# A change to a kernel

A Trainium2 kernel in raw Bass for eight cores. Each change is traced through the code before it is run; then its result is given, and at the end why.

## The inputs

From the reference program:

~~~python
kernel_name = 'mk_recurrent_d2_jaxref_1024_1cded3'
~~~

The reference program's inputs, by name, type and shape, before any split over the cores:

~~~text
L0_attn_x: float32 [8, 2048, 1024]
L0_attn_Wq: float32 [16, 64, 1024]
L0_attn_bq: float32 [16, 64]
L0_attn_Wk: float32 [16, 64, 1024]
L0_attn_bk: float32 [16, 64]
L0_attn_Wv: float32 [16, 64, 1024]
L0_attn_bv: float32 [16, 64]
L0_ffn_w_gate: float32 [2816, 1024]
L0_ffn_w_up: float32 [2816, 1024]
L0_ffn_w_down: float32 [1024, 2816]
L1_attn_norm_w: float32 [1024]
L1_attn_A_w: float32 [1024, 1024]
L1_attn_A_b: float32 [1024]
L1_attn_B_w: float32 [1024, 1024]
L1_attn_C_w: float32 [1024, 1024]
L1_attn_D_w: float32 [1024, 1024]
L1_attn_out_w: float32 [1024, 1024]
L1_attn_out_b: float32 [1024]
L1_ffn_norm_weight: float32 [1024]
L1_ffn_gate_w: float32 [8, 1024]
L1_ffn_w1: float32 [8, 2048, 1024]
L1_ffn_b1: float32 [8, 2048]
L1_ffn_w2: float32 [8, 1024, 2048]
L1_ffn_b2: float32 [8, 1024]
~~~

## The kernel

This version passes the check below. Parts that the changes do not touch are left out, as marked.

~~~python
import numpy as np
import ml_dtypes
import concourse.bass as bass
import concourse.mybir as mybir
from concourse.bass_types import AP
from concourse.bass_utils import run_bass_kernel_spmd
F32 = mybir.dt.float32
BF16 = mybir.dt.bfloat16
I32 = mybir.dt.int32
U16 = mybir.dt.uint16
AF = mybir.ActivationFunctionType
ALU = mybir.AluOpType
AX = mybir.AxisListType
B, S, D = 8, 2048, 1024
NT = S // 128
ND = D // 128
H, HD = 16, 64
NP = H // 2
FFN_I = 2816
MOE_H = 2048
NE = 8
class _NullInst:
    def then_inc(self, *a, **k):
        return self
class _NullEng:
    def __getattr__(self, name):
        def f(*a, **k):
            return _NullInst()
        return f
class Ctr:
    def __init__(self, handle):
        self.h = handle
        self.v = 0
    def bump(self, n=1):
        self.v += n
        return self.v
class Prog:
    def __init__(self, which, eng, sems):
        null = _NullEng()
        self.which = which
        self.te = eng if which == "tensor" else null
        self.ve = eng if which == "vector" else null
        self.se = eng if which == "scalar" else null
        self.gp = eng if which == "gpsimd" else null
        self.sy = eng if which == "sync" else null
        self.eng = eng
        for name, h in sems.items():
            setattr(self, name, Ctr(h))
        for g, n in SEM_GROUPS.items():
            setattr(self, g, [getattr(self, f"{g}{i}") for i in range(n)])
def run_block(nc, sems, narrative):
    with nc.Block() as block:
        @block.sync
        def _(e):
            narrative(Prog("sync", e, sems))
        @block.gpsimd
        def _(e):
            narrative(Prog("gpsimd", e, sems))
        @block.tensor
        def _(e):
            narrative(Prog("tensor", e, sems))
        @block.vector
        def _(e):
            narrative(Prog("vector", e, sems))
        @block.scalar
        def _(e):
            narrative(Prog("scalar", e, sems))
def alloc_sems(nc, names):
    return {n: nc.semaphore(n).__enter__() for n in names}
SEM_NAMES = ["sx0", "sx1", "sw0", "sw1", "sw2", "sw3", "gw0", "gw1", "gw2",
             "gw3", "gpd", "sac", "sb2", "ted", "ved", "sed", "std0", "std1",
             "stx0", "stx1", "pod", "scs", "zfs", "tal"]
SEM_GROUPS = {"rings": 8, "wfs": 3, "xts": 8, "xrs": 3, "b2s": 2, "oss": 2, "gas": 4,
              "fin": 4, "xld": 4, "xtr": 4, "rowl": 3, "qbo": 3, "wqk": 2,
              "wvl": 1, "cst": 2, "sot": 2, "wdt": 1, "sld": 1, "xml": 1, "x1o": 1,
              "nwl": 1, "zst": 1, "tst": 1, "zld": 4, "wfl": 4, "owl": 2, "x2l": 4}
SEM_NAMES += [f"{g}{i}" for g, n in SEM_GROUPS.items() for i in range(n)]
class _NSWrap:
    def __init__(self, nc, pfx):
        self._nc = nc
        self._pfx = pfx
    def alloc_sbuf_tensor(self, name, shape, dtype, **kw):
        return self._nc.alloc_sbuf_tensor(self._pfx + name, shape, dtype, **kw)
    def alloc_sbuf_tensor_at(self, name, shape, dtype, **kw):
        return self._nc.alloc_sbuf_tensor_at(self._pfx + name, shape, dtype, **kw)
    def __getattr__(self, a):
        return getattr(self._nc, a)
def phase_barrier(p):
    ctrs = [getattr(p, n) for n in SEM_NAMES]
    for eng in (p.te, p.ve, p.se, p.gp, p.sy):
        for c in ctrs:
            if c.v > 0:
                eng.wait_ge(c.h, c.v)
def strided_ap(t, offset, dims):
    base = t[:].ap[0]
    return AP(t[:].tensor, t[:].offset + offset, [list(base)] + [list(d) for d in dims])
def done_by(inst, ctr, n=1):
    inst.then_inc(ctr.h, n)
    return (ctr, ctr.bump(n))
def after(eng, *tokens):
    for t in tokens:
        if t is not None:
            eng.wait_ge(t[0].h, t[1])
def make_shared(nc, base):
    at = [(base + 31) // 32 * 32]
    sh = {}
    for name, rows, cols, dtype, size in (
            ("ident", 128, 128, BF16, 2), ("identf", 128, 128, F32, 4),
            ("maskd", 128, 128, BF16, 2), ("ones", 128, 128, BF16, 2),
            ("tri", 128, 128, BF16, 2), ("bqs", 128, 8, F32, 4), ("bks", 128, 8, F32, 4),
            ("rs", 128, 8, F32, 4), ("bst", 128, 48, F32, 4), ("mv", 128, 2 * NT, F32, 4),
            ("rstd", 128, NT, F32, 4), ("c0", 128, NT, F32, 4), ("kon", 128, 8, F32, 4),
            ("bm", 128, 64, F32, 4), ("rc", 128, 64, F32, 4),
            ("mv1", 128, 2 * NT, F32, 4), ("rstd1", 128, NT, F32, 4),
            ("c01", 128, NT, F32, 4), ("rq", 128, NT, F32, 4), ("nn", 128, 8, F32, 4),
            ("cf", 128, 8, F32, 4), ("b1s", 128, 128, F32, 4), ("abs", 128, 8, F32, 4),
            ("nwa", 128, 8, F32, 4), ("nw2a", 128, 8, F32, 4),
            ("gwf", 128, ND * NE, F32, 4), ("gws", 128, ND * NE, BF16, 2),
            ("rcs", 128, 2 * NE, F32, 4), ("zcol", 128, 1, F32, 4),
            ("wt1", 128, NT, F32, 4), ("wt2", 128, NT, F32, 4), ("ps1", 128, NT, I32, 4),
            ("ps2", 128, NT, I32, 4), ("cnt", 128, 1, F32, 4), ("flag", 128, 1, I32, 4)):
        sh[name] = nc.alloc_sbuf_tensor_at("s_" + name, [rows, cols], dtype, offset=at[0])
        at[0] += (cols * size + 31) // 32 * 32
    wa = at[0]
    sh["zT"] = nc.alloc_sbuf_tensor_at("s_zT", [128, ND * S], BF16, offset=wa)
    return sh, wa
def make_l0(nc, dram, pq, sh, wa, pfx="a_"):
    x_h = dram["x"]
    s_h = dram["s0"]
    x1_h = dram["x1"]
    gu_h = dram["wgu"]
    wd_h = dram["wd_flat"]
    wp_h = dram["wd_pre"]
    wp_ = wp_h.ap()
    wd2 = AP(wp_.tensor, wp_.offset, [[FFN_I, D], [1, FFN_I]])
    KB = 1024
    def place(name, shape, dtype, off):
        return nc.alloc_sbuf_tensor_at(pfx + name, shape, dtype, offset=off)
    ident, identf, maskd, ones = sh["ident"], sh["identf"], sh["maskd"], sh["ones"]
    bqs, bks, rs, bst = sh["bqs"], sh["bks"], sh["rs"], sh["bst"]
    mv, rstd, c0, kon = sh["mv"], sh["rstd"], sh["c0"], sh["kon"]
    bm, rc = sh["bm"], sh["rc"]
    mv1, rstd1, c01, rq, nn, cf = (sh["mv1"], sh["rstd1"], sh["c01"], sh["rq"], sh["nn"],
                                   sh["cf"])
    xa = wa + 88 * KB
    ta = xa + 44 * KB
    wgu = place("wgu", [128, 45056], BF16, wa)
    xt = [place(f"xt{i}", [128, D], F32, wa + (48 + 4 * i) * KB) for i in range(4)]
    xnb = [place(f"xnb{i}", [128, D], BF16, wa + (64 + 2 * i) * KB) for i in range(4)]
    xnT = place("xnT", [128, ND * S], BF16, xa)
    wqk = [place(f"wqk{i}", [128, 2 * D], BF16, xa + (32 + 4 * i) * KB) for i in range(2)]
    wv = place("wv", [128, 2 * D], BF16, xa + 40 * KB)
    wdT = place("wdT", [128, 22 * D], BF16, xa)
    qT = [place(f"qT{i}", [128, S], BF16, ta + 4 * i * KB) for i in range(2)]
    kT = [place(f"kT{i}", [128, S], BF16, ta + (8 + 4 * i) * KB) for i in range(2)]
    vb = ta + 16 * KB
    vs = [place(f"vs{i}", [128, NT * 260], BF16, vb + 8320 * i) for i in range(2)]
    ea = vb + 2 * 8320
    ex = [place(f"ex{i}", [128, D], BF16, ea + 2 * i * KB) for i in range(3)]
    sT = place("sT", [65, D], F32, ea + 6 * KB)
    so = [place(f"so{i}", [128, 512], F32, ea + (10 + 2 * i) * KB) for i in range(2)]
    ua = ea + 14 * KB
    row = [place(f"row{i}", [128, D], F32, ua + 4 * i * KB) for i in range(3)]
    qb = [place(f"qb{i}", [128, D], BF16, ua + (12 + 2 * i) * KB) for i in range(3)]
    xqT = [place(f"xqT{i}", [128, D], BF16, ua + (18 + 2 * i) * KB) for i in range(2)]
    bvr = place("bvr", [1, D], BF16, ua + 20 * KB)
    assert ua + 24 * KB <= 229344, ua + 24 * KB
    hh = place("hh", [128, FFN_I], F32, ta)
    hqT = [place(f"hqT{i}", [128, FFN_I], BF16, ta + 11264 + 5632 * i) for i in range(2)]
    ma = ta + 2 * 11264
    gg = place("gg", [128, D], F32, ma)
    st = place("st", [128, D], F32, ma + 4 * KB)
    xm = place("xm", [128, D], F32, ma + 8 * KB)
    xr = place("xr", [128, D], F32, ma + 12 * KB)
    nw2b = place("nw2b", [128, D], F32, ma + 16 * KB)
    zb = place("zb", [128, D], BF16, ma + 20 * KB)
    tb = place("tb", [128, D], BF16, ma + 22 * KB)
    assert ma + 24 * KB <= ua + 64, (ma + 24 * KB, ua)
    SL = [(s * 512, min(512, FFN_I - s * 512)) for s in range(6)]
    UNITS = [("d", u, 0, 0) for u in range(22)]
    for s_, (h0_, hw_) in enumerate(SL):
        for r_ in range(hw_ // 128):
            UNITS += [("w", s_, 0, r_), ("w", s_, 1, r_)]
    UNITS.insert(len(UNITS) - 5, ("x", 0, 0, 0))
    NU = len(UNITS)
    def blocks(ap):
        return ap.rearrange("p (n w) -> p n w", w=16)
    def spread(ap):
        return AP(ap.tensor, ap.offset, [list(ap.ap[0]), list(ap.ap[1]), [0, 16]])
    def pair(t, off, stride, n, w):
        b = t[:]
        return AP(b.tensor, b.offset + off, [list(b.ap[0]), [stride, n], [1, w]])
    def narrative(p, layer1):
        V, A, T, G, Y = p.ve, p.se, p.te, p.gp, p.sy
        given = {}
        nxt = layer1(p, given)
        k_xl, k_xn, k_xT, k_xfree = {}, {}, {}, {}
        def load_x(i):
            after(Y, k_xn.get(i - 4))
            k_xl[i] = done_by(Y.dma_start(out=xt[i % 4][:],
                                          in_=x_h.ap()[i * 128:(i + 1) * 128, :]),
                              p.xld[i % 4], 16)
        for i in range(4):
            load_x(i)
        for t, h in ((identf, "ident"), (bqs, "bq_act"), (bks, "bk_act")):
            k_con = done_by(Y.dma_start(out=t[:], in_=dram[h].ap()), p.cst0, 16)
        k_wqk, k_wv = {}, {}
        def load_wqk(hp, free=None):
            after(G, free)
            k_wqk[hp] = done_by(G.dma_start(
                out=wqk[hp % 2][:], in_=dram["wqk_t"].ap()[hp]), p.wqk[hp % 2], 16)
        def load_wv(g, free=None):
            after(G, free)
            k_wv[g] = done_by(G.dma_start(out=wv[:], in_=dram["wv_t"].ap()[g]),
                              p.wvl0, 16)
# ... lines 216 to 226 left out
        def stats(i):
# ... lines 228 to 242 left out
            k = done_by(G.tensor_tensor(c_, c_, kon[:, 4:5], ALU.mult), p.pod)
            after(A, k, k_xT.get(i - 4))
            k_xn[i] = done_by(A.activation(xnb[i % 4][:], xt[i % 4][:], AF.Identity,
                                           bias=c_, scale=r_), p.sed)
            if i + 4 < NT:
                load_x(i + 4)
            after(Y, k_xn[i])
            k_xT[i] = done_by(Y.dma_start_transpose(
                out=xnT[:].rearrange("p (j s) -> p j s", j=ND)[:, :, i * 128:(i + 1) * 128],
                in_=xnb[i % 4][:]), p.xtr[i % 4], 16)
# ... lines 253 to 300 left out
        def weights():
            for u, (kind, s, gu, r) in enumerate(UNITS):
# ... lines 303 to 320 left out
                elif kind == "d":
                    k_qfree[n] = done_by(Y.dma_start(
                        out=wp_h.ap()[s * 128:(s + 1) * 128, :], in_=q[:]),
                        p.qbo[n % 3], 16)
                    k_wd.append(k_qfree[n])
                else:
                    h0, hw = SL[s]
                    if s == 3:
                        after(Y, *(k_xT[i] for i in range(NT - 4, NT)))
                    b0 = s * 8192 + gu * ND * hw
                    k_qfree[n] = done_by(Y.dma_start_transpose(
                        out=wgu[:, b0:b0 + ND * hw].rearrange("p (j c) -> p j c", j=ND)
                        [:, :, r * 128:(r + 1) * 128], in_=q[:]), p.qbo[n % 3], 16)
                    k_ws[s].append(k_qfree[n])
        k_misc = {}
        nm = [0]
        busy = [False]
        def misc():
            n = nm[0]
            nm[0] += 1
            return 6 + n % 2
# ... lines 342 to 344 left out
        def proj_qk(hp, qt, which):
# ... lines 346 to 348 left out
            if hp == 0:
                after(T, *(k_xT[i] for i in range(4 * qt, 4 * qt + 4)))
            for j in range(ND):
                inst = T.matmul(pq[b][:],
# ... lines 353 to 363 left out
            (k_q, k_k)[which][hp, qt] = k
            busy[0] = False
            yield 1.0
        def proj_v(g, i):
# ... lines 368 to 370 left out
            if g == 0:
                after(T, k_xT[i])
            for j in range(ND):
                T.matmul(pq[b][:, 0:256], xnT[:, j * S + i * 128:j * S + (i + 1) * 128],
                         wv[:, j * 256:(j + 1) * 256], start=(j == 0), stop=False)
                yield 0.5
            k_vd[g] = done_by(T.matmul(pq[b][:, 0:256], ones[0:1, :],
                                       bvr[:, g * 256:(g + 1) * 256],
                                       start=False, stop=True), p.ted)
            after(A, k_vd[g], k_init)
            k = done_by(A.activation(
# ... lines 382 to 384 left out
            k_v[g, i] = k
            busy[0] = False
            yield 0.5
        def quarter0(n):
            yield from proj_qk(0, n, 0)
            yield from proj_qk(0, n, 1)
            for i in range(4 * n, 4 * n + 4):
                yield from proj_v(0, i)
# ... lines 393 to 412 left out
        STEPS = [(hp, qt, kc) for hp in range(NP) for qt in range(4)
                 for kc in range(4 * qt + 4)]
        NS = len(STEPS)
        def shape(n):
            hp, qt, kc = STEPS[n]
            c = max(0, kc - 4 * qt) * 128
            return c, 512 - c
        k_S, k_ex, k_av = {}, {}, {}
        k_sT, k_tr, k_so, k_st = {}, {}, {}, {}
        def scores(n):
# ... lines 423 to 433 left out
            if diag:
                for hd in range(2):
                    inst = T.matmul(pq[b + hd][:, c:c + 128], ident[:], maskd[:],
                                    start=False, stop=True)
            k_S[n] = done_by(inst, p.ted)
        def expo(n):
            c, w = shape(n)
            after(A, k_S[n])
            k_ex[n] = done_by(A.activation(
                pair(ex[n % 3], c, 512, 2, w), pair(pq[2 * (n % 2)], c, 512, 2, w),
                AF.Exp), p.sed)
# ... lines 445 to 457 left out
        def sums_out(u, n):
            after(A, k_av[n], k_tr.get(u - 1))
            A.activation(sT[:, 0:512], pq[4][0:65, :], AF.Identity)
            k_sT[u] = done_by(A.activation(sT[:, 512:1024], pq[5][0:65, :], AF.Identity),
                              p.sed)
# ... lines 463 to 489 left out
        FW = [96 + 64 + 33] + [97] * 5 + [64, 0]
        wt = [0.35 + shape(n)[1] / 512 for n in range(NS)]
        WST = sum(wt[0:40])
        tm = []
        for n in range(NS):
            w = shape(n)[1] / 512
            f = FW[STEPS[n][0]] * wt[n] / WST
            tm.append(max(0.25 + 0.67 * w + 0.224 * f, 0.3 + w))
        wsum = sum(tm)
        for i in range(4):
# ... lines 500 to 506 left out
        def work(cost):
            spent[1] += cost
            while wleft[0] and spent[0] < spent[1]:
                c = next(wgen, None)
                if c is None:
                    wleft[0] = False
                else:
                    spent[0] += c
# ... lines 515 to 529 left out
        def filler(cost, until=None):
            fcost[1] += cost
            while fleft[0] and (fcost[0] < fcost[1] or (until and not until())):
                c = next(fill, None)
                if c is None:
                    fleft[0] = False
                else:
                    fcost[0] += c
        pend = []
        def step(n, look):
# ... lines 540 to 553 left out
            if last:
                sums_out(u, n)
                pend.append((u, n + 2))
            if look < NS:
                expo(look)
# ... lines 559 to 561 left out
            if kc == 0 and qt == (0 if hp else 3) and hp + 2 < NP:
                load_wqk(hp + 2, k_pd[hp])
            if hp == NP - 1 and len(k_wdT) < ND and (n - 40 * hp) % 5 == 0:
                if not k_wdT:
                    after(Y, k_pd[NP - 1], k_vd[3], *k_wd)
                r = len(k_wdT)
                k_wdT.append(done_by(Y.dma_start_transpose(
                    out=wdT[:].rearrange("p (j n) -> p j n", j=22)
                    [:, :, r * 128:(r + 1) * 128],
# ... lines 571 to 593 left out
        def load_xr(t):
            if t >= NT:
                return
            r_ = row[(X1 + t) % 3]
            after(Y, k_rfree.get(X1 + t - 3))
            k_xr[t] = done_by(Y.dma_start(out=r_[:], in_=x_h.ap()[t * 128:(t + 1) * 128, :]),
                              p.rowl[(X1 + t) % 3], 16)
        def norm_x(t):
            if t >= NT:
                return
            r_ = row[(X1 + t) % 3]
            after(A, k_xr[t])
            k_xin[t] = done_by(A.activation(r_[:], r_[:], AF.Identity,
                                            bias=c0[:, t:t + 1], scale=rstd[:, t:t + 1]),
                               p.sed)
        k_gu, k_h, k_hT, k_dn, k_g, k_mx, k_x1, k_sl, k_xm = ({} for _ in range(9))
        def quant_x(t):
            n = nq[0]
            nq[0] += 1
            k_rfree[X1 + t], k = yield from quant(row[(X1 + t) % 3][:], qb[n % 3][:], 64,
                                                  k_xin[t], k_qfree.get(n - 3))
            after(Y, k, k_gu.get((t - 2, 5)))
            k_xq[t] = k_qfree[n] = done_by(Y.dma_start_transpose(
                out=xqT[t % 2][:].rearrange("p (j c) -> p j c", j=ND), in_=qb[n % 3][:]),
                p.qbo[n % 3], 16)
            load_xr(t + 3)
        PC = [(0, 1024), (1024, 1024), (2048, 768)]
        def quant_h(t, i):
            n = nq[0]
            nq[0] += 1
            o, w = PC[i]
            k_hq[t, i], k = yield from quant(hh[:, o:o + w], qb[n % 3][:, 0:w], w // 16,
                                             None, k_qfree.get(n - 3))
            after(Y, k, k_dn.get(t - 2))
            k_hT[t, i] = k_qfree[n] = done_by(Y.dma_start_transpose(
                out=hqT[t % 2][:, o:o + w].rearrange("p (j c) -> p j c", c=128),
                in_=qb[n % 3][:, 0:w]), p.qbo[n % 3], 16)
# ... lines 631 to 743 left out
        def token_rows(t):
            after(G, k_xr1[t], k_ts.get(t - 1))
            if t == 0:
                after(G, (p.nwl0, 16))
            k_xf[t] = done_by(G.tensor_tensor(tb[:], xr[:], nw2b[:], ALU.mult), p.pod)
            after(Y, k_xf[t])
            k_ts[t] = given["t", t] = done_by(Y.dma_start(
                out=dram["t"].ap()[t * 128:(t + 1) * 128, :], in_=tb[:]), p.tst0, 16)
        def run(gen):
            for _ in gen:
                pass
        def part(gen, cost):
            while cost > 0:
                c = next(gen, None)
                if c is None:
                    return
                cost -= c
# ... lines 761 to 846 left out
def make_l1_attn(nc, dram, pq, pfx="c_"):
# ... lines 848 to 857 left out
    xt = [nc.alloc_sbuf_tensor(f"xt{i}", [128, D], F32) for i in range(2)]
    xn1t = [nc.alloc_sbuf_tensor(f"xn1t{i}", [128, D], F32) for i in range(2)]
    xn2b = [nc.alloc_sbuf_tensor(f"xn2b{i}", [128, D], BF16) for i in range(2)]
    tmp = nc.alloc_sbuf_tensor("tmp", [128, D], F32)
    xn2T = nc.alloc_sbuf_tensor("xn2T", [128, ND * S], BF16)
    hT = nc.alloc_sbuf_tensor("hT", [128, ND * S], BF16)
    wsl = [nc.alloc_sbuf_tensor(f"wsl{i}", [128, 4 * ND * 128], BF16) for i in range(2)]
    owT = nc.alloc_sbuf_tensor("owT", [128, ND * D], BF16)
    ab_sb = nc.alloc_sbuf_tensor("ab_sb", [128, 8], F32)
    nwb = nc.alloc_sbuf_tensor("nwb", [128, D], F32)
    obb = nc.alloc_sbuf_tensor("obb", [128, D], F32)
    nwr = nc.alloc_sbuf_tensor("nwr", [1, D], BF16)
    obr = nc.alloc_sbuf_tensor("obr", [1, D], BF16)
    onesb = nc.alloc_sbuf_tensor("onesb", [1, 128], BF16)
    ident = nc.alloc_sbuf_tensor("ident_s", [128, 128], BF16)
    stats = nc.alloc_sbuf_tensor("stats", [128, 32], F32)
    ga = nc.alloc_sbuf_tensor("ga", [128, S], F32)
    gb_ = nc.alloc_sbuf_tensor("gb_", [128, S], F32)
    gc = nc.alloc_sbuf_tensor("gc", [128, S], F32)
    gd = nc.alloc_sbuf_tensor("gd", [128, S], F32)
    hs_ = nc.alloc_sbuf_tensor("hs_", [128, S], F32)
    zcol = nc.alloc_sbuf_tensor("zcol", [128, 1], F32)
    s1t = [nc.alloc_sbuf_tensor(f"s1t{i}", [128, D], F32) for i in range(2)]
    def narrative(p):
# ... lines 882 to 900 left out
        for (dst, row) in ((nwb, nwr), (obb, obr)):
            for vh in range(2):
                bank = pq[6 + vh]
                p.te.wait_ge(p.ved.h, ve_init)
                if len(se_bc) >= 2:
                    p.te.wait_ge(p.sed.h, se_bc[-2])
                p.te.matmul(bank[:], onesb[:], row[:, vh * 512:(vh + 1) * 512],
# ... lines 908 to 910 left out
                p.se.activation(dst[:, vh * 512:(vh + 1) * 512], bank[:],
                                AF.Identity, scale=1.0).then_inc(p.sed.h, 1)
                se_bc.append(p.sed.bump())
        se_bcast = se_bc[-1]
        sx = [p.sx0, p.sx1]
# ... lines 916 to 921 left out
        for i in range(NT):
# ... lines 923 to 933 left out
            _emit_layernorm(p, xn1t[sl][:], xt[sl][:], stt).then_inc(p.sed.h, 1)
            se_xn.append(p.sed.bump())
            p.sy.wait_ge(p.sed.h, se_xn[i])
            p.sy.dma_start(out=xn1_h.ap()[i * 128:(i + 1) * 128, :],
# ... lines 938 to 965 left out
            p.ve.nop()
            ve_x2.append(p.ved.v)
            bank = pq[4 + i % 2]
            pb_bf = bank[:].bitcast(BF16)
# ... lines 970 to 975 left out
            inst.then_inc(p.ted.h, 1)
            te_tr.append(p.ted.bump())
            p.ve.wait_ge(p.ted.h, te_tr[i])
            p.ve.tensor_copy(
                strided_ap(xn2T, i * 128, [[S, ND], [1, 128]]),
                pb_bf[:].rearrange("p (j c) -> p j c", j=ND)).then_inc(p.ved.h, 1)
            ve_evac.append(p.ved.bump())
            ve_x2[i] = ve_evac[i]
        ve_xn2T = ve_evac[-1]
# ... lines 985 to 989 left out
        for nk in range(ND):
# ... lines 991 to 1003 left out
            for w in range(4):
                for ch in range(4):
                    bank = pq[(w * 4 + ch) % 2]
                    if not (nk == 0 and w == 0 and ch < 2):
                        p.te.wait_ge(p.sed.h, se_ev[(w * 4 + ch - 2) % 100]
                                     if False else se_gprev2)
                    for j in range(ND):
                        inst = p.te.matmul(
# ... lines 1012 to 1098 left out
def make_l1_ffn(nc, dram, pq, pfx="d_"):
# ... lines 1100 to 1112 left out
    xt = [nc.alloc_sbuf_tensor(f"xt{i}", [128, D], F32) for i in range(2)]
    tmp = nc.alloc_sbuf_tensor("tmp", [128, D], F32)
    tb = [nc.alloc_sbuf_tensor(f"tb{i}", [128, D], BF16) for i in range(2)]
    tT = nc.alloc_sbuf_tensor("tT", [128, ND * S], BF16)
    acc = nc.alloc_sbuf_tensor("acc", [128, NT * D], F32)
    hTh = nc.alloc_sbuf_tensor("hTh", [128, NHC2 * 512], BF16)
    w1e = nc.alloc_sbuf_tensor("w1e", [128, ND * MOE_H], BF16)
    w2e = nc.alloc_sbuf_tensor("w2e", [128, NHC2 * D], BF16)
    gwTs = nc.alloc_sbuf_tensor("gwTs", [128, ND * NE], BF16)
    b1s = nc.alloc_sbuf_tensor("b1s", [128, 128], F32)
    b2r = nc.alloc_sbuf_tensor("b2r", [1, D], BF16)
    b2b = nc.alloc_sbuf_tensor("b2b", [128, D], F32)
    nwb = nc.alloc_sbuf_tensor("nwb", [128, D], F32)
    nwr = nc.alloc_sbuf_tensor("nwr", [1, D], BF16)
    onesb = nc.alloc_sbuf_tensor("onesb", [1, 128], BF16)
    ident = nc.alloc_sbuf_tensor("ident_s", [128, 128], BF16)
    stats = nc.alloc_sbuf_tensor("stats", [128, 32], F32)
    gl = nc.alloc_sbuf_tensor("gl", [128, NT * NE], F32)
    comb = nc.alloc_sbuf_tensor("comb", [128, NT * NE], F32)
    gsc = nc.alloc_sbuf_tensor("gsc", [128, 16], F32)
# ... lines 1133 to 1137 left out
    def narrative(p):
# ... lines 1139 to 1157 left out
        for vh in range(2):
# ... lines 1159 to 1164 left out
            p.se.activation(nwb[:, vh * 512:(vh + 1) * 512], bank[:],
                            AF.Identity, scale=1.0).then_inc(p.sed.h, 1)
            se_bc.append(p.sed.bump())
        se_bcast = se_bc[-1]
        sx = [p.sx0, p.sx1]
# ... lines 1170 to 1172 left out
        for i in range(NT):
# ... lines 1174 to 1206 left out
            p.se.activation(tb[sl][:], tmp[:], AF.Identity,
                            scale=stt[:, 2:3]).then_inc(p.sed.h, 1)
            se_t.append(p.sed.bump())
            bank = pq[4 + i % 2]
            pb_bf = bank[:].bitcast(BF16)
# ... lines 1212 to 1219 left out
            inst.then_inc(p.ted.h, 1)
            te_tr.append(p.ted.bump())
            p.ve.wait_ge(p.ted.h, te_tr[i])
            p.ve.tensor_copy(
                strided_ap(tT, i * 128, [[S, ND], [1, 128]]),
                pb_bf[:].rearrange("p (j c) -> p j c", j=ND)).then_inc(p.ved.h, 1)
            ve_evac.append(p.ved.bump())
        ve_tT = ve_evac[-1]
        se_lg = {}
# ... lines 1229 to 1283 left out
        for e in range(NE):
# ... lines 1285 to 1291 left out
            for q in range(4):
# ... lines 1293 to 1297 left out
                p.gp.dma_start(
# ... lines 1299 to 1301 left out
                    [:, :, q * 512:(q + 1) * 512]).then_inc(sq.h, 16)
                w1qv.append((sq, sq.bump(16)))
            if e >= 1:
                p.gp.wait_ge(p.ted.h, te_b_done)
# ... lines 1306 to 1435 left out
CAP = 576
NBLK = CAP // 128
SLOTS = NE * CAP
HALF = CAP // 2
K0 = 4
def make_l1(nc, dram, pq, sh, wa, pfx="e_"):
# ... lines 1442 to 1451 left out
    KB = 1024
    def place(name, shape, dtype, off):
        return nc.alloc_sbuf_tensor_at(pfx + name, shape, dtype, offset=off)
# ... lines 1455 to 1485 left out
    def temp(name, cols, dtype, nbytes):
        t = place(name, [128, cols], dtype, tmp[0])
        tmp[0] += nbytes
        return t
# ... lines 1490 to 1498 left out
    def b3(t, n, w):
        b = t[:]
        return AP(b.tensor, b.offset, [list(b.ap[0]), [1, n], [0, w]])
    def r3(t):
        return t[:].rearrange("p (t e) -> p t e", e=NE)
    def rc3(k):
        b = rcs[:]
        return AP(b.tensor, b.offset + k * NE, [list(b.ap[0]), [0, NT], [1, NE]])
    def two_banks(b):
        x = pq[b]
        return AP(x.tensor, x.offset, [list(x.ap[0]), [512, 2], [1, HALF]])
    def narrative(p, l0):
        V, A, T, G, Y = p.ve, p.se, p.te, p.gp, p.sy
# ... lines 1512 to 1533 left out
        def load_w(nk, free=None):
            for w in range(4):
                after(Y, k_wm.get((nk - 1, w)), free)
                k_wf[nk, w] = done_by(Y.dma_start(out=wf[w][:], in_=w_h.ap()[nk, w]),
                                      p.wfl[w], 16)
        def scale_w(nk, w):
            after(V, k_wf[nk, w])
            if w == 0:
                after(V, ab_free.get(nk - 2))
            k_w[nk] = k_wm[nk, w] = done_by(V.tensor_tensor(
                wb[nk % 2][:, w * D:(w + 1) * D].rearrange("p (j n) -> p j n", j=ND),
                wf[w][:].rearrange("p (j n) -> p j n", j=ND), b3(nwa, ND, 128),
                ALU.mult), p.ved)
        k_zT = {}
        def load_z(g):
            after(Y, l0["z", 4 * g + 3], l0["gu", 1])
            k_zT[g] = done_by(Y.dma_start_transpose(
                out=zT[:].rearrange("p (j s) -> p j s", j=ND)[:, :, g * 512:(g + 1) * 512],
                in_=z_h.ap()[g * 512:(g + 1) * 512, :]), p.zld[g], 16)
        load_w(0, l0["gu", 2])
        yield
# ... lines 1555 to 1566 left out
        def chunk(nk, ch):
            w_ = wb[nk % 2]
            r = n_ch[0] % 2
            n_ch[0] += 1
            for n, w in (("d", 3), ("b", 1), ("a", 0), ("c", 2)):
                b = "dbac".index(n)
                bank = pq[b]
                after(T, k_bank.get(b), k_w[nk])
                if nk == 0:
                    after(T, k_zT[ch], k_z12 if ch == 3 else None)
                for j in range(ND):
                    inst = T.matmul(bank[:], w_[:, w * D + j * 128:w * D + (j + 1) * 128],
                                    zT[:, j * S + ch * 512:j * S + (ch + 1) * 512],
                                    start=(j == 0), stop=(j == ND - 1))
                k_mm = done_by(inst, p.ted)
                g_ = gt[n][r]
                if n == "b":
                    after(V, k_mm, k_g["d"][r])
                    k_bank[b] = k_g["b"][r] = done_by(V.tensor_tensor(
                        g_[:], bank[:], gt["d"][r][:], ALU.mult), p.ved)
                    V.drain()
                    continue
                if n == "d":
                    after(A, k_mm, k_g["b"].get(r))
                    inst = A.activation(g_[:], bank[:], AF.Sigmoid)
                elif n == "a":
                    after(A, k_mm, k_hT.get(r))
                    inst = A.activation(g_[:], bank[:], AF.Sigmoid, bias=abs_[:, nk:nk + 1])
                else:
                    after(A, k_mm, k_hT.get(r))
                    inst = A.activation(g_[:], bank[:], AF.Sigmoid)
                k_bank[b] = k_g[n][r] = done_by(inst, p.sed)
                if n == "a":
                    after(V, k_g["a"][r])
                    init = zcol[:] if ch == 0 else carry[0]
                    V.tensor_tensor_scan(gt["b"][r][:], gt["a"][r][:], gt["b"][r][:],
                                         init, ALU.mult, ALU.add)
                    carry[0] = gt["b"][r][:, 511:512]
                    V.drain()
                elif n == "c":
                    after(V, k_g["c"][r])
                    k_hT[r] = done_by(V.tensor_tensor(
                        hT[:, nk * S + ch * 512:nk * S + (ch + 1) * 512],
                        gt["c"][r][:], gt["b"][r][:], ALU.mult), p.ved)
            ab_free[nk] = k_mm
        load_z(2)
        after(Y, l0["z", 12])
        k_z12 = done_by(Y.dma_start_transpose(
            out=zT[:].rearrange("p (j s) -> p j s", j=ND)[:, :, 1536:1664],
            in_=z_h.ap()[1536:1664, :]), p.zld3, 16)
        chunk(0, 0)
        load_w(1)
        yield
        chunk(0, 1)
        scale_w(1, 0)
        yield
        k_zT[3] = l0["z", NT - 1]
        after(Y, l0["t", NT - 1], l0["x1", NT - 1])
        k_tall = done_by(Y.dma_start(
            out=tall[:].rearrange("p (t d) -> p t d", d=D),
            in_=t_h.ap().rearrange("(t p) d -> p t d", p=128)), p.tal, 16)
        piece_tok, piece_free = {}, {}
        piece_next = [0]
        def load_piece():
            k = piece_next[0]
            if k >= 8 * NE:
                return
            piece_next[0] += 1
            e, i = k // 8, k % 8
            if k >= 8:
                after(G, piece_free[k - 8])
            if i < 4:
                d_ = ring[i][:].rearrange("p (j h) -> p j h", j=ND)
                s_ = w1_h.ap()[e].rearrange("(j p) h -> p j h", p=128) \
                    [:, :, i * 512:(i + 1) * 512]
            else:
                q = i - 4
                d_ = ring[i][:].rearrange("p (j d) -> p j d", j=4)
                s_ = w2_h.ap()[e].rearrange("(j p) d -> p j d", p=128) \
                    [:, 4 * q:4 * q + 4, :]
            piece_tok[k] = done_by(G.dma_start(out=d_, in_=s_), p.rings[k % 8], 16)
        after(G, l0["dn"], k_zT[3])
        for i in range(4):
            load_piece()
        chunk(0, 2)
        scale_w(1, 1)
        scale_w(1, 2)
        scale_w(1, 3)
        chunk(0, 3)
        lgp = pq[6]
        after(T, l0["g"], k_gw)
        for tc in range(NT):
            for j in range(ND):
                inst = T.matmul(lgp[:, tc * NE:(tc + 1) * NE],
                                zT[:, j * S + tc * 128:j * S + (tc + 1) * 128],
                                gws[:, j * NE:(j + 1) * NE],
                                start=(j == 0), stop=(j == ND - 1))
        k_lg = done_by(inst, p.ted)
        def top(src, one, best):
            V.tensor_reduce(best[:], r3(src), axis=AX.X, op=ALU.max)
            V.drain()
            V.tensor_tensor(r3(rk), r3(src), b3(best, NT, NE), ALU.is_equal)
            V.drain()
            V.tensor_tensor(r3(rk), r3(rk), rc3(0), ALU.mult)
            V.drain()
            V.tensor_reduce(mx[:], r3(rk), axis=AX.X, op=ALU.max)
            V.drain()
            V.tensor_tensor(r3(one), rc3(0), b3(mx, NT, NE), ALU.is_equal)
            V.drain()
        load_w(2)
        chunk(1, 0)
        after(V, k_lg, l0["rq"], l0["t", NT - 1])
        V.tensor_tensor(r3(lg), lgp[:, 0:W8].rearrange("p (t e) -> p t e", e=NE),
                        b3(rq, NT, NE), ALU.mult)
        V.drain()
        top(lg, oh1, m1)
        V.scalar_tensor_tensor(ta[:], oh1[:], -1e30, lg[:], ALU.mult, ALU.add)
        V.drain()
        top(ta, oh2, m2)
        k_m = done_by(V.tensor_tensor(msk[:], oh1[:], oh2[:], ALU.add), p.ved)
        k_d = done_by(V.tensor_tensor(m1[:], m1[:], m2[:], ALU.subtract), p.ved)
        after(A, k_d)
        A.activation(wt1[:], m1[:], AF.Sigmoid)
        k_wt = done_by(A.activation(wt2[:], m1[:], AF.Sigmoid, scale=-1.0), p.sed)
        chunk(1, 1)
        rkp = pq[7]
        after(T, k_m, k_tri)
        T.matmul(rkp[:, 0:W8], tri[:], msk[:], start=True, stop=False)
        for s in range(1, NT):
            inst = T.matmul(rkp[:, s * NE:W8], ones[:], msk[:, 0:W8 - s * NE],
                            start=False, stop=(s == NT - 1))
        done_by(inst, p.ted)
        ctp = pq[6]
        for tc in range(NT):
            inst = T.matmul(ctp[:, 0:NE], ones[:], msk[:, tc * NE:(tc + 1) * NE],
                            start=(tc == 0), stop=(tc == NT - 1))
        k_rk = done_by(inst, p.ted)
        after(V, k_rk, k_wt)
        V.tensor_scalar(ta[:], rkp[:, 0:W8], float(CAP), 1e6, ALU.is_ge, ALU.mult)
        V.tensor_tensor(r3(rk), rkp[:, 0:W8].rearrange("p (t e) -> p t e", e=NE),
                        rc3(1), ALU.add)
        V.tensor_reduce(cnt[:], ctp[:, 0:NE], axis=AX.X, op=ALU.max)
        V.drain()
        V.tensor_tensor(rk[:], rk[:], ta[:], ALU.add)
        V.tensor_scalar(flag[:], cnt[:], float(CAP), None, ALU.is_gt)
        V.drain()
        V.tensor_tensor(oh1[:], oh1[:], rk[:], ALU.mult)
        V.tensor_tensor(oh2[:], oh2[:], rk[:], ALU.mult)
        V.drain()
        V.tensor_reduce(m1[:], r3(oh1), axis=AX.X, op=ALU.add)
        V.tensor_reduce(m2[:], r3(oh2), axis=AX.X, op=ALU.add)
        V.drain()
        V.tensor_copy(ps1[:], m1[:])
        k_pos = done_by(V.tensor_copy(ps2[:], m2[:]), p.ved)
        last_slot = G.to_reg(SLOTS - 1)
        after(G, k_pos, k_fill, k_tall)
        for tc in range(NT):
            for ps in (ps1, ps2):
                k_sc = done_by(G.indirect_dma_start(
                    out=xs_h.ap(), out_offset=bass.IndirectOffsetOnAxis(ps[:, tc:tc + 1], 0),
                    in_=tall[:, tc * D:(tc + 1) * D], in_offset=None,
                    bounds_check=last_slot, oob_is_err=False), p.scs, 16)
        scale_w(2, 0)
        scale_w(2, 1)
        chunk(1, 2)
        scale_w(2, 2)
        scale_w(2, 3)
        chunk(1, 3)
        k_xT, k_mm1 = {}, {}
        def load_xT(e):
            if e < NE:
                after(Y, k_mm1.get(e - 2), k_sc if e == 0 else None,
                      k_first if e == 1 else None)
                k_xT[e] = done_by(Y.dma_start_transpose(
                    out=xTe[e % 2][:].rearrange("p (j c) -> p j c", j=ND),
                    in_=xs_h.ap()[e * CAP:(e + 1) * CAP, :]), p.xrs[e % 2], 16)
        for nk in range(2, K0):
            load_w(nk + 1)
            if nk == K0 - 1:
                load_xT(0)
            for ch in range(4):
                chunk(nk, ch)
                for w in ((), (0, 1), (2, 3), ())[ch]:
                    scale_w(nk + 1, w)
        k_first = k_hT[(n_ch[0] - 1) % 2]
        k_wfree = k_wm[K0, 3]
        k_b2, b2_free = {}, {}
        def load_b2(e):
            after(Y, b2_free.get(e - 2), k_first if e < 2 else None)
            k_b2[e] = done_by(Y.dma_start(
                out=b2b[e % 2][:],
                in_=b2_h.ap()[:, e * D:(e + 1) * D].partition_broadcast(128)),
                p.b2s[e % 2], 16)
        load_b2(0)
        after(G, k_sc, k_xT[0])
        for i in range(4):
            load_piece()
        k_h, k_mm2, k_o = {}, {}, {}
        ost_n = [0]
        for e in range(NE):
            if e + 1 < NE:
                load_b2(e + 1)
            load_xT(e + 1)
            after(T, k_xT[e])
            for hc in range(16):
                b = (hc % 2) * 2
                if hc % 4 == 0:
                    after(T, piece_tok[e * 8 + hc // 4])
                after(T, k_bank.get(b), k_bank.get(b + 1))
                wp = ring[hc // 4]
                for j in range(ND):
                    for n in range(2):
                        inst = T.matmul(
                            pq[b + n][:, 0:HALF],
                            wp[:, j * 512 + (hc % 4) * 128: j * 512 + (hc % 4 + 1) * 128],
                            xTe[e % 2][:, j * CAP + n * HALF: j * CAP + (n + 1) * HALF],
                            start=(j == 0), stop=(j == ND - 1))
                k_mm = done_by(inst, p.ted)
                if hc % 4 == 3:
                    piece_free[e * 8 + hc // 4] = k_mm
                    load_piece()
                after(A, k_mm, k_pos if e == 0 and hc == 0 else None)
                k_bank[b] = k_bank[b + 1] = k_h[e] = done_by(A.activation(
                    hTe[:, hc * CAP:(hc + 1) * CAP].rearrange("p (n c) -> p n c", n=2),
                    two_banks(b), AF.Gelu, bias=b1s[:, e * 16 + hc: e * 16 + hc + 1]),
                    p.sed)
            k_mm1[e] = k_mm
            after(T, k_h[e], k_pos if e == 0 else None)
            for q in range(4):
                after(T, piece_tok[e * 8 + 4 + q])
            for blk in range(NBLK + 1):
                o_ = ost[ost_n[0] % 2]
                k_o_free = k_o.get(ost_n[0] - 2)
                s0 = e * CAP + blk * 128
                if blk == NBLK:
                    b = 4 + (blk % 2) * 2
                    after(T, k_mm2.get(b))
                    for hc in range(16):
                        for half in range(2):
                            inst = T.matmul(
                                pq[b][64 * half:64 * half + 64, :],
                                hTe[:, hc * CAP + blk * 128: (hc + 1) * CAP],
                                ring[4 + hc // 4][:, (hc % 4) * D + half * 512:
                                                  (hc % 4) * D + (half + 1) * 512],
                                start=(hc == 0), stop=(hc == 15),
                                tile_position=(0, 64 * half))
                    k_mm = done_by(inst, p.ted)
                    after(V, k_mm, k_b2[e], k_o_free)
                    for half in range(2):
                        q_ = slice(64 * half, 64 * half + 64)
                        k_mm2[b] = done_by(V.tensor_tensor(
                            o_[q_, 0:512], pq[b][q_, :],
                            b2b[e % 2][q_, half * 512:(half + 1) * 512], ALU.add), p.ved)
                    after(Y, k_mm2[b])
                    for half in range(2):
                        k_o[ost_n[0]] = done_by(Y.dma_start(
                            out=os_h.ap()[s0:s0 + 64, half * 512:(half + 1) * 512],
                            in_=o_[64 * half:64 * half + 64, 0:512]), p.oss[ost_n[0] % 2], 16)
                    ost_n[0] += 1
                    continue
                for half in range(2):
                    b = 4 + (blk % 2) * 2 + half
                    after(T, k_mm2.get(b))
                    for hc in range(16):
                        inst = T.matmul(
                            pq[b][:],
                            hTe[:, hc * CAP + blk * 128: hc * CAP + (blk + 1) * 128],
                            ring[4 + hc // 4][:, (hc % 4) * D + half * 512:
                                              (hc % 4) * D + (half + 1) * 512],
                            start=(hc == 0), stop=(hc == 15))
                    k_mm = done_by(inst, p.ted)
                    after(V, k_mm, k_b2[e])
                    if half == 0:
                        after(V, k_o_free)
                    k_mm2[b] = done_by(V.tensor_tensor(
                        o_[:, half * 512:(half + 1) * 512], pq[b][:],
                        b2b[e % 2][:, half * 512:(half + 1) * 512], ALU.add), p.ved)
                after(Y, k_mm2[b])
                k_o[ost_n[0]] = done_by(Y.dma_start(
                    out=os_h.ap()[s0:s0 + 128, :], in_=o_[:]), p.oss[ost_n[0] % 2], 16)
                ost_n[0] += 1
            b2_free[e] = k_mm2[b]
            for q in range(4):
                piece_free[e * 8 + 4 + q] = k_mm
            for q in range(4):
                load_piece()
        k_moe = k_mm
        k_oall = [k_o[ost_n[0] - 2], k_o[ost_n[0] - 1]]
        k_gy, gb_free, k_xg = {}, {}, {}
        def gather_pair(tc):
            r = tc % 2
            after(Y, k_moe if tc == 0 else k_gy.get(tc - 8))
            k_xg[tc] = done_by(Y.dma_start(
                out=gy[:, tc * D:(tc + 1) * D], in_=x_h.ap()[tc * 128:(tc + 1) * 128, :]),
                p.xts[tc % 8], 16)
            after(G, *(k_oall if tc == 0 else ()))
            after(G, gb_free.get(tc - 2))
            ks = []
            for n, (ps, buf) in enumerate(((ps1, gb0), (ps2, gb1))):
                ks.append(done_by(G.indirect_dma_start(
                    out=buf[r][:], out_offset=None, in_=os_h.ap(),
                    in_offset=bass.IndirectOffsetOnAxis(ps[:, tc:tc + 1], 0),
                    bounds_check=last_slot, oob_is_err=False), p.gas[2 * r + n], 16))
            return ks
        def gate_tile(tc, ks):
            r = tc % 2
            g_ = gy[:, tc * D:(tc + 1) * D]
            after(A, k_xg[tc])
            k = done_by(A.activation(g_, g_, AF.Identity, bias=c0[:, tc:tc + 1],
                                     scale=rstd[:, tc:tc + 1]), p.sed)
            after(V, k, *ks)
            V.scalar_tensor_tensor(g_, gb0[r][:], wt1[:, tc:tc + 1], g_,
                                   ALU.mult, ALU.add)
            V.drain()
            k_gy[tc] = gb_free[tc] = done_by(V.scalar_tensor_tensor(
                g_, gb1[r][:], wt2[:, tc:tc + 1], g_, ALU.mult, ALU.add), p.ved)
        k_pair = {}
        after(Y, *k_oall)
        load_w(K0 + 1)
        for tc in range(2):
            k_pair[tc] = gather_pair(tc)
        seen = [0]
        def gate_step():
            seen[0] += 1
            tc = seen[0] - 3
            if 0 <= tc < NT:
                gate_tile(tc, k_pair[tc])
                if tc + 2 < NT:
                    k_pair[tc + 2] = gather_pair(tc + 2)
        k_ow = {}
        def load_ow(i, free):
            after(G, *free)
            k_ow[i] = done_by(G.dma_start(
                out=ow[i][:].rearrange("p (j n) -> p j n", j=4),
                in_=dram["outwT"].ap()[i * 512:(i + 1) * 512, :]
                .rearrange("(j p) n -> p j n", p=128)), p.owl[i], 16)
        for nk in range(K0, ND):
            if K0 < nk < ND - 1:
# ... lines 1905 to 1918 left out
        def load_x(tc):
            if tc < NT:
                after(Y, k_ab if tc % 4 >= 2 else None, k_moe, b2_free[NE - 1],
                      k_x2f.get(tc - 4))
                k_x2[tc] = done_by(Y.dma_start(
                    out=xt2[tc % 4][:], in_=x_h.ap()[tc * 128:(tc + 1) * 128, :]),
                    p.x2l[tc % 4], 16)
        after(T, k_ow[0], k_ow[1], k_hT[0], k_hT[1], k_ob)
        for tc in range(3):
            load_x(tc)
        left = list(range(seen[0] - 2, NT))
        for tc in range(NT):
# ... lines 1931 to 1944 left out
            for half in range(2):
                b = 4 + (tc % 2) * 2 + half
                after(T, k_ps.get(b), k_mm2.get(b))
                T.matmul(pq[b][:], ones[0:1, :], obr[:, half * 512:(half + 1) * 512],
                         start=True, stop=False)
                for j in range(ND):
                    inst = T.matmul(pq[b][:], hT[:, j * S + tc * 128: j * S + (tc + 1) * 128],
                                    ow[j // 4][:, (j % 4) * D + half * 512:
                                               (j % 4) * D + (half + 1) * 512],
                                    start=False, stop=(j == ND - 1))
                k_y = done_by(inst, p.ted)
                after(V, k_y, k_n)
# ... lines 1957 to 1969 left out
_EXT_INPUTS = [
# ... lines 1971 to 1981 left out
_INTERNALS = [("s0", [S, D]), ("x1", [S, D]), ("xn1", [S, D]), ("s1", [S, D]),
              ("os", [SLOTS, D])]
_INTERNALS_BF = [("wd_pre", [FFN_I, D]), ("xs", [SLOTS, D]), ("z", [S, D]), ("t", [S, D])]
def build_fused():
    nc = bass.Bass("TRN2", target_bir_lowering=False)
    dram = {}
    for n, sh in _EXT_INPUTS:
        dram[n] = nc.dram_tensor(n, sh, F32, kind="ExternalInput")
    for n, sh in _INTERNALS:
        dram[n] = nc.dram_tensor(n, sh, F32, kind="Internal")
    for n, sh in _INTERNALS_BF:
        dram[n] = nc.dram_tensor(n, sh, BF16, kind="Internal")
    dram["out"] = nc.dram_tensor("out", [S, D], F32, kind="ExternalOutput")
    psum = nc.alloc_psum_tensor("psum", [128, 4096], F32)
# ... lines 1996 to 2005 left out
    def narrative(p):
        narrA(p, narrE)
        with p.eng.If(p.eng.value_load(sh["flag"][0:1, 0:1])):
            phase_barrier(p)
            narrC(p)
            phase_barrier(p)
            narrD(p)
# ... lines 2013 to 2085 left out
def kernel(**inputs):
    shared, x = _prep_inputs(inputs)
    nc = build_fused()
    maps = [dict(shared, x=np.ascontiguousarray(x[b])) for b in range(B)]
    res = run_bass_kernel_spmd(nc, maps, core_ids=list(range(B)))
    return np.stack([r["out"] for r in res.results])
~~~

## The check

Each version is built for the chip and then run in the instruction-level simulator with its race detector on. The run must end, and the outputs must be finite and agree with the reference within bounds. A version can fail by a data race, a semaphore race, a deadlock, NaN or inf, wrong values, a read of memory that it has not written, or a refusal by the build. The simulator fills memory that was never written with NaN and refuses most reads of bytes that still belong to an earlier tile.

## Change 1, to the kernel above

~~~diff
--- before.py
+++ after.py
@@ -1720,12 +1720,15 @@
         k_pos = done_by(V.tensor_copy(ps2[:], m2[:]), p.ved)
         last_slot = G.to_reg(SLOTS - 1)
         after(G, k_pos, k_fill, k_tall)
+        k_scw = []
         for tc in range(NT):
             for ps in (ps1, ps2):
+                after(G, k_scw[-4] if len(k_scw) >= 4 else None)
                 k_sc = done_by(G.indirect_dma_start(
                     out=xs_h.ap(), out_offset=bass.IndirectOffsetOnAxis(ps[:, tc:tc + 1], 0),
                     in_=tall[:, tc * D:(tc + 1) * D], in_offset=None,
                     bounds_check=last_slot, oob_is_err=False), p.scs, 16)
+                k_scw.append(k_sc)
         scale_w(2, 0)
         scale_w(2, 1)
         chunk(1, 2)
~~~

### Trace

1. Hunk list. There is one hunk in `make_l1`, in the scatter loop over `tc` and `(ps1, ps2)`. It creates a Python list `k_scw`. Before each scatter it adds `after(G, k_scw[-4] if len(k_scw) >= 4 else None)`, and after each it appends `k_sc`. Touched: semaphore `scs` (a single handle), the Pool queue, and the timing of scatters from `tall` into `xs`. No buffer, bank, shape or index changes.

2. Names and legality. `k_scw` is filled from `done_by`, which returns `(ctr, value)`; `after` turns that into `eng.wait_ge(t[0].h, t[1])`. With fewer than four entries the argument is `None`, which `after` skips. `G` is a null object in the other four engines' passes, and their counters still bump, so values agree everywhere. The new instruction is an ordinary wait on the Pool queue, and no operand changes.

3. The counts by hand, taking `scs` from zero in this loop. There are 16 tiles times 2, so 32 scatters, each adding 16. Scatter 0 carries token 16, scatter 1 carries 32, scatter 2 carries 48, scatter 3 carries 64. Before scatter 4 the list has four entries and `k_scw[-4]` is scatter 0's token: wait `scs >= 16`. Before scatter 5 the wait is 32. Before scatter 16 it is scatter 12's token, 208. Before scatter 31 it is scatter 27's, 448. The final token is 512. If `scs` had an earlier value, all numbers would shift alike.

4. Could the waits hang? Each waits for a DMA issued four places earlier on the same queue, whose increments come from the DMA and need nothing later from Pool. The total issued before scatter 4 is 64, and 16 is asked for; before scatter 31 it is 496, and 448 is asked for. Every threshold is reachable, so there is no cycle.

5. What is in flight at the first new wait? Scatters 0 to 3 are issued back to back with nothing between them, since the first four passes through `after` are empty. All four post to the same `p.scs`. Can `scs >= 16` be met by anything but scatter 0? Each DMA posts its 16 counts as its engines finish, and the Trainium skill (DMA: Bandwidth & Descriptors) says that two DMAs in flight sharing one semaphore let the later one's early engine completions fill the count, and advises one semaphore per in-flight slot. So 16 may be made of 10 counts from scatter 0 and 6 from scatter 1, or of scatter 1 alone.

6. Does the Pool queue order those completions? The same skill text states that completion through one engine or queue is not ordered by issue, and that across the 16 DMA engines nothing orders them. Issue order on `G` therefore does not close the question. Nor does an unrelated wait: the lines between `after(G, k_pos, k_fill, k_tall)` and the scatters contain no other wait.

7. A middle trip. Before scatter 16 the wait is 208 = 13 times 16. Scatters 13, 14 and 15 have been issued, so up to 256 counts can arrive. The wait meant for scatter 12 can be met with scatter 12 unfinished and 13 finished. The same holds for all 28 new waits, always with three later DMAs able to contribute.

8. How was `scs` used before? Only the last token, `k_sc` = 512, is waited on in the printed consumers, `load_xT(0)` and `after(G, k_sc, k_xT[0])`, and `phase_barrier` in the flag arm waits for the same 512. At that value every increment issued is required, so no choice of increments exists. Elsewhere partial progress is tracked through separate handles: `p.rings[k % 8]`, `p.gas[2 * r + n]`, `p.x2l[tc % 4]`, `p.oss[ost_n[0] % 2]`. The new waits are the ones that break that pattern.

9. Does the ambiguity corrupt data? `tall` is only read by the scatters, `ps1` and `ps2` are only read, and `xs` is first read after the full 512. No printed consumer relies on the intermediate waits, so values would remain correct. The fault lies in the wait itself: it can be satisfied by different sets of increments.

10. Weighing. No deadlock, no new data access and no build rule is involved. The remaining fault is the intermediate `scs` threshold with four DMAs in flight on one semaphore, met first at the wait before scatter 4, on the straight path of every run. With the race detector on, a semaphore race is expected there; the residual chance of passing is a detector that treats one Pool queue's completions as ordered.

Verdict before the run: it fails with a semaphore race (chance of passing: 7 in 100).

### Result

The version failed with a semaphore race.

~~~text
SemaphoreRace: Pool (I-2379) waits for semaphore $121 scs >= 16, which can be met by Pool (I-2375) (incremented it to 16) and also by Pool (I-2378) (incremented it to 64): on hardware the wait may pass after either.
~~~

## Trying a fix

Step 5 found this fault: before scatter 4, Pool (I-2379) waits for scs >= 16, which I-2375 or I-2378 can meet. With this wait kept, give the four scatters in flight four counters. The two printed readers of k_sc must then wait for the last token of each.

~~~diff
--- before.py
+++ after.py
@@ -74,5 +74,6 @@
               "fin": 4, "xld": 4, "xtr": 4, "rowl": 3, "qbo": 3, "wqk": 2,
               "wvl": 1, "cst": 2, "sot": 2, "wdt": 1, "sld": 1, "xml": 1, "x1o": 1,
-              "nwl": 1, "zst": 1, "tst": 1, "zld": 4, "wfl": 4, "owl": 2, "x2l": 4}
+              "nwl": 1, "zst": 1, "tst": 1, "zld": 4, "wfl": 4, "owl": 2, "x2l": 4,
+              "scw": 4}
 SEM_NAMES += [f"{g}{i}" for g, n in SEM_GROUPS.items() for i in range(n)]
 class _NSWrap:
@@ -1728,5 +1729,5 @@
                     out=xs_h.ap(), out_offset=bass.IndirectOffsetOnAxis(ps[:, tc:tc + 1], 0),
                     in_=tall[:, tc * D:(tc + 1) * D], in_offset=None,
-                    bounds_check=last_slot, oob_is_err=False), p.scs, 16)
+                    bounds_check=last_slot, oob_is_err=False), p.scw[len(k_scw) % 4], 16)
                 k_scw.append(k_sc)
         scale_w(2, 0)
@@ -1739,5 +1740,5 @@
         def load_xT(e):
             if e < NE:
-                after(Y, k_mm1.get(e - 2), k_sc if e == 0 else None,
+                after(Y, k_mm1.get(e - 2), *(k_scw[-4:] if e == 0 else ()),
                       k_first if e == 1 else None)
                 k_xT[e] = done_by(Y.dma_start_transpose(
@@ -1762,5 +1763,5 @@
                 p.b2s[e % 2], 16)
         load_b2(0)
-        after(G, k_sc, k_xT[0])
+        after(G, *k_scw[-4:], k_xT[0])
         for i in range(4):
             load_piece()
~~~

Scatter n waits for scatter n - 4 on the same counter, so each counter has one scatter in flight and every threshold names one completion. Each counter ends at 8 times 16 = 128, and the four final tokens together cover all 32 scatters. The printed names give 100 semaphores; four more make 104. The remaining risks are a left-out reader of k_sc, which would see only one counter, and a left-out reservation of semaphores; both seem small. Chance of passing: 91 in 100.

The patched version passed the check.

The run confirms that one counter per slot, with both printed readers of `k_sc` taking `k_scw[-4:]`, passes the check; the patched version was not run on a chip. The patch cures the fault: it keeps the limit of four scatters in flight and gives up no part of the change, for four more semaphores. No printed line uses `p.scs` any more, and the lines show no other place to mend.

## Why change 1 failed

The deciding rule comes from the message and from the Trainium skill's DMA page: a wait for part of the total on a semaphore that several DMAs in flight share does not name one of them, and their queue does not order their completions.

Before the change these lines were protected by waiting only on the final `k_sc`, 512, which needs every increment.

On a chip the wait could pass early, but it guards no bytes: `tall` and the indices are only read until the wait for 512, and `xs` is read after 512. Its results should stand (not run).

The trace in hindsight. The forecast was right. Step 5 decided it, and step 6 closed the escape through Pool queue order. Recounting gives 32 scatters, 28 waits, 208 and 448 as thresholds, and 512 at the end, as written. The result settles two doubts: the condition "taking `scs` from zero" in step 3, since the message shows the first increment reaching 16, and step 10's residual chance that one Pool queue's completions count as ordered. Step 5 and step 6 rest on printed lines; the patched version bears out the same reading.

To carry over. When a change adds a wait on an intermediate count of a DMA semaphore, check whether a later DMA on that same semaphore may already be in flight. It is harmless only if it is ordered after the increments that the wait counts, for instance because it was issued behind a wait for them. Otherwise wait for the full total of what is in flight, or give each in-flight slot its own semaphore and make every consumer that needs all of the transfers wait on all of the semaphores.
